# Reordering of the ScalarE loop body: transposed-probability copies and the layer-1 query/key copies out of PSUM

A Trainium2 kernel in raw Bass, reviewed for correctness before it was run.

## The reference

~~~python
import numpy as np
import jax
import jax.numpy as jnp
def _softmax(x, axis=-1):
    return jax.nn.softmax(x, axis=axis)
def _gelu(x):
    return jax.nn.gelu(x, approximate=True)
def _silu(x):
    return jax.nn.silu(x)
def _sigmoid(x):
    return jax.nn.sigmoid(x)
def _layernorm(x, axis=-1, eps=1e-05):
    m = jnp.mean(x, axis=axis, keepdims=True)
    v = jnp.var(x, axis=axis, keepdims=True)
    return (x - m) / jnp.sqrt(v + eps)
def _scatter_add(tgt, idx, src, axis=0):
    return tgt.at[idx].add(src)
def _segment_sum(src, seg, n):
    return jax.ops.segment_sum(src, seg, n)
kernel_name = 'mk_conv_seq_d2_conv_nchw512_r4_6c5825'
def setup_inputs(seed: int=0):
    np.random.seed(seed)
    _w = jnp.asarray
    def _rec_inputs():
        import jax
        import jax.numpy as jnp
        _gk = jax.random.key(seed)
        x = -0.0003929 + 0.9999 * jax.random.normal(jax.random.fold_in(_gk, 1), (32, 128, 32, 32), jnp.float32)
        return x
    x = _rec_inputs()
    def _L0_conv_setup():
        import jax, jax.numpy as jnp
        import numpy as np
        GROUPS = 32
        EPS = 1e-05
        def _group_norm(x, w, b):
            B, C, H, W = x.shape
            xg = x.reshape(B, GROUPS, C // GROUPS, H, W)
            mean = xg.mean(axis=(2, 3, 4), keepdims=True)
            var = xg.var(axis=(2, 3, 4), keepdims=True)
            xg = (xg - mean) * jax.lax.rsqrt(var + EPS)
            return xg.reshape(B, C, H, W) * w[None, :, None, None] + b[None, :, None, None]
        key = jax.random.key(seed)
        ks = jax.random.split(key, 7)
        B, C, H, W = (32, 128, 32, 32)
        x = jax.random.normal(ks[0], (B, C, H, W), dtype=jnp.float32)
        gn_w = jnp.ones((C,), dtype=jnp.float32)
        gn_b = jnp.zeros((C,), dtype=jnp.float32)
        qkv_w = jax.random.normal(ks[1], (3 * C, C), dtype=jnp.float32) * C ** (-0.5)
        qkv_b = jax.random.normal(ks[2], (3 * C,), dtype=jnp.float32) * 0.02
        proj_w = jax.random.normal(ks[3], (C, C), dtype=jnp.float32) * C ** (-0.5)
        proj_b = jax.random.normal(ks[4], (C,), dtype=jnp.float32) * 0.02
        return {'x': x, 'gn_w': gn_w, 'gn_b': gn_b, 'qkv_w': qkv_w, 'qkv_b': qkv_b, 'proj_w': proj_w, 'proj_b': proj_b}
    _L0_conv_all = _L0_conv_setup()
    _L0_conv_in = {k: v for k, v in _L0_conv_all.items() if k in ('gn_w', 'gn_b', 'qkv_w', 'qkv_b', 'proj_w', 'proj_b')}
    del _L0_conv_all
    def _L1_conv_setup():
        import jax, jax.numpy as jnp
        import numpy as np
        B, C, H, W = (4, 128, 16, 16)
        CQK = C // 8
        key = jax.random.key(seed)
        ks = jax.random.split(key, 8)
        s = 0.05
        return {'x': jax.random.normal(ks[0], (B, C, H, W), dtype=jnp.float32), 'Wq': jax.random.normal(ks[1], (CQK, C), dtype=jnp.float32) * s, 'bq': jax.random.normal(ks[2], (CQK,), dtype=jnp.float32) * s, 'Wk': jax.random.normal(ks[3], (CQK, C), dtype=jnp.float32) * s, 'bk': jax.random.normal(ks[4], (CQK,), dtype=jnp.float32) * s, 'Wv': jax.random.normal(ks[5], (C, C), dtype=jnp.float32) * s, 'bv': jax.random.normal(ks[6], (C,), dtype=jnp.float32) * s, 'gamma': jax.random.normal(ks[7], (1,), dtype=jnp.float32)}
    _L1_conv_all = _L1_conv_setup()
    _L1_conv_in = {k: v for k, v in _L1_conv_all.items() if k in ('Wq', 'bq', 'Wk', 'bk', 'Wv', 'bv', 'gamma')}
    del _L1_conv_all
    return {'x': x, 'L0_conv_gn_w': _L0_conv_in['gn_w'], 'L0_conv_gn_b': _L0_conv_in['gn_b'], 'L0_conv_qkv_w': _L0_conv_in['qkv_w'], 'L0_conv_qkv_b': _L0_conv_in['qkv_b'], 'L0_conv_proj_w': _L0_conv_in['proj_w'], 'L0_conv_proj_b': _L0_conv_in['proj_b'], 'L1_conv_Wq': _L1_conv_in['Wq'], 'L1_conv_bq': _L1_conv_in['bq'], 'L1_conv_Wk': _L1_conv_in['Wk'], 'L1_conv_bk': _L1_conv_in['bk'], 'L1_conv_Wv': _L1_conv_in['Wv'], 'L1_conv_bv': _L1_conv_in['bv'], 'L1_conv_gamma': _L1_conv_in['gamma']}
def reference(x, L0_conv_gn_w, L0_conv_gn_b, L0_conv_qkv_w, L0_conv_qkv_b, L0_conv_proj_w, L0_conv_proj_b, L1_conv_Wq, L1_conv_bq, L1_conv_Wk, L1_conv_bk, L1_conv_Wv, L1_conv_bv, L1_conv_gamma):
    import jax
    import jax.numpy as jnp
    def _L0_conv_ref(x, gn_w, gn_b, qkv_w, qkv_b, proj_w, proj_b):
        import jax, jax.numpy as jnp
        import numpy as np
        GROUPS = 32
        EPS = 1e-05
        def _group_norm(x, w, b):
            B, C, H, W = x.shape
            xg = x.reshape(B, GROUPS, C // GROUPS, H, W)
            mean = xg.mean(axis=(2, 3, 4), keepdims=True)
            var = xg.var(axis=(2, 3, 4), keepdims=True)
            xg = (xg - mean) * jax.lax.rsqrt(var + EPS)
            return xg.reshape(B, C, H, W) * w[None, :, None, None] + b[None, :, None, None]
        B, C, H, W = x.shape
        h = _group_norm(x, gn_w, gn_b).reshape(B, C, H * W)
        qkv = jnp.einsum('oc,bcn->bon', qkv_w, h) + qkv_b[None, :, None]
        q, k, v = jnp.split(qkv, 3, axis=1)
        scale = C ** (-0.5)
        attn = jax.nn.softmax(jnp.einsum('bcn,bcm->bnm', q, k) * scale, axis=-1)
        h = jnp.einsum('bcm,bnm->bcn', v, attn)
        h = jnp.einsum('oc,bcn->bon', proj_w, h) + proj_b[None, :, None]
        return x + h.reshape(B, C, H, W)
    def _L1_conv_ref(x, Wq, bq, Wk, bk, Wv, bv, gamma):
        import jax, jax.numpy as jnp
        import numpy as np
        B, C, H, W = (4, 128, 16, 16)
        CQK = C // 8
        b, c, h, w = x.shape
        hw = h * w
        q = jnp.einsum('bchw,dc->bdhw', x, Wq) + bq[None, :, None, None]
        k = jnp.einsum('bchw,dc->bdhw', x, Wk) + bk[None, :, None, None]
        v = jnp.einsum('bchw,dc->bdhw', x, Wv) + bv[None, :, None, None]
        q = q.reshape(b, -1, hw)
        k = k.reshape(b, -1, hw)
        v = v.reshape(b, -1, hw)
        attn = jax.nn.softmax(jnp.einsum('bdi,bdj->bij', q, k), axis=-1)
        out = jnp.einsum('bcj,bij->bci', v, attn).reshape(b, c, h, w)
        return gamma[0] * out + x
    def _gn(v, G=32, eps=1e-05):
        B_, C_, H_, W_ = v.shape
        g = v.reshape(B_, G, C_ // G, H_, W_)
        m = jnp.mean(g, axis=(2, 3, 4), keepdims=True)
        s = jnp.var(g, axis=(2, 3, 4), keepdims=True)
        return ((g - m) / jnp.sqrt(s + eps)).reshape(v.shape)
    def _ln_c(v, eps=1e-06):
        m = jnp.mean(v, axis=1, keepdims=True)
        s = jnp.var(v, axis=1, keepdims=True)
        return (v - m) / jnp.sqrt(s + eps)
    def _ln_t(v, eps=1e-05):
        m = jnp.mean(v, axis=-1, keepdims=True)
        s = jnp.var(v, axis=-1, keepdims=True)
        return (v - m) / jnp.sqrt(s + eps)
    def _to_tokens(v):
        B_, C_, H_, W_ = v.shape
        return v.reshape(B_, C_, H_ * W_).transpose(0, 2, 1)
    def _from_tokens(t, like):
        B_, C_, H_, W_ = like.shape
        return t.transpose(0, 2, 1).reshape(B_, C_, H_, W_)
    x = _L0_conv_ref(x, L0_conv_gn_w, L0_conv_gn_b, L0_conv_qkv_w, L0_conv_qkv_b, L0_conv_proj_w, L0_conv_proj_b)
    x = _L1_conv_ref(x, L1_conv_Wq, L1_conv_bq, L1_conv_Wk, L1_conv_bk, L1_conv_Wv, L1_conv_bv, L1_conv_gamma)
    return x
_drawn_inputs = setup_inputs
def setup_inputs(seed=0):
    import zlib
    import numpy as np
    out = dict(_drawn_inputs(seed))
    spreads = {'L0_conv_gn_w': (1.0, 0.2), 'L0_conv_gn_b': (0.0, 0.1)}
    factors = {'L0_conv_proj_b': 2.794,
     'L1_conv_Wq': 8.0,
     'L1_conv_bq': 8.0,
     'L1_conv_Wk': 8.0,
     'L1_conv_bk': 8.0,
     'L1_conv_Wv': 8.0,
     'L1_conv_bv': 8.0}
    for name, (base, spread) in spreads.items():
        noise = np.random.default_rng([zlib.crc32(name.encode()), seed]).standard_normal(out[name].shape)
        drawn = base * np.exp(spread * noise) if base else spread * noise
        out[name] = jnp.asarray(drawn.astype(out[name].dtype))
    for name, factor in factors.items():
        out[name] = (out[name] * factor).astype(out[name].dtype)
    return out
~~~

## The kernel before

This version passed the check below.

Parts that the change does not touch are left out, as marked.

~~~python
from contextlib import ExitStack
import concourse.bass as bass
from concourse import mybir
F32 = mybir.dt.float32
F16 = mybir.dt.float16
ALU = mybir.AluOpType
ACT = mybir.ActivationFunctionType
AX = mybir.AxisListType
IMAGES = 32
C = 128
N = 1024
HALF = 512
TILES = N // C
PER_HALF = TILES // 2
CQK = C // 8
GROUP = C // 32
EPS = 1e-5
W_UP = 64.0
P_UP = 4096.0
STACK = 96
BN = 6
class Image:
# ... lines 23 to 38 left out
def build(nc, x, gn_w, gn_b, qkv_w, qkv_b, proj_w, proj_b, Wq, bq, Wk, bk, Wv, bv, gamma, out):
    ctx = ExitStack()
    with ctx:
        def sb(name, shape, dt=F32):
            return ctx.enter_context(nc.sbuf_tensor(name, shape, dt))
        def sem(name):
            return ctx.enter_context(nc.semaphore(name))
# ... lines 46 to 95 left out
        scores = [ctx.enter_context(nc.psum_tensor(f"scores{l}", [C, N], F32)) for l in range(2)]
        turned = [ctx.enter_context(nc.psum_tensor(f"turned{l}", [C, HALF], F32)) for l in range(2)]
        side = [ctx.enter_context(nc.psum_tensor(f"side{l}", [C, HALF], F32)) for l in range(2)]
# ... lines 99 to 142 left out
        GN_STEPS = 10
        SETUP_DVE_ALL = 15
        V_PLACES = ((4, 0), (4, 1))
        QK_PLACES = ((5, 0), (5, 1), (6, 0), (7, 0))
        N_LOADS = 16
        K_SIDE, Q_SIDE = 1, 0
# ... lines 149 to 197 left out
        def _(pool):
            nc.gpsimd.memset(b1_qk[:, :], 0.0).then_inc(zeroed, 1)
            nc.gpsimd.memset(w1_qk_t[:, :], 0.0).then_inc(consts_made, 1)
            nc.gpsimd.memset(ident[:, :], 0.0).then_inc(consts_made, 1)
            nc.gpsimd.memset(group_mean[:, :], 1.0 / GROUP).then_inc(consts_made, 1)
            pool.wait_ge(consts_made, 3)
            nc.gpsimd.affine_select(out=ident[:, :], in_=ident[:, :], compare_op=ALU.not_equal, fill=1.0,
                                    base=0, pattern=[[-1, C]], channel_multiplier=1).then_inc(consts_made, 1)
            gm = group_mean[:, :].rearrange("p (g e) -> p g e", e=GROUP)
            nc.gpsimd.affine_select(out=gm, in_=gm, compare_op=ALU.is_ge, fill=0.0, base=0,
                                    pattern=[[-GROUP, C // GROUP], [0, GROUP]],
                                    channel_multiplier=1).then_inc(consts_made, 1)
            nc.gpsimd.memset(minus_half[:, :], -0.5).then_inc(consts_made, 1)
            pool.wait_ge(consts_made, 6)
            nc.gpsimd.affine_select(out=gm, in_=gm, compare_op=ALU.is_ge, fill=0.0, base=GROUP - 1,
                                    pattern=[[GROUP, C // GROUP], [0, GROUP]],
                                    channel_multiplier=-1).then_inc(consts_made, 1)
            def stand_apart():
                pool.sem_inc(waited, 1)
            def normalise(layer, it, k):
                im, t = tile_of(layer, it, k)
                if no_tile(layer, im, t):
                    return
                pool.wait_ge(inverted[layer], im.n * TILES + t + 1)
                stand_apart()
                nc.gpsimd.tensor_scalar(prob[layer][:, t % 2, :], prob[layer][:, t % 2, :],
                                        rinv[layer][:, t:t + 1], P_UP, ALU.mult,
                                        ALU.mult).then_inc(normed[layer], 1)
            def gn_rsqrt(im):
                pool.wait_ge(gn_dve, im.n * GN_STEPS + 7)
                nc.gpsimd.tensor_tensor(gs[:, 3:4], gs[:, 6:7], minus_half[:, :],
                                        ALU.pow).then_inc(gn_root, 1)
            def h_full(im):
                pool.wait_ge(gn_dve, im.n * GN_STEPS + GN_STEPS)
                if not (isinstance(im.n, int) and im.n == 0):
                    pool.wait_ge(h_tail_done, im.n)
                stand_apart()
                nc.gpsimd.tensor_scalar(h32[:, :], x_raw[:, :], gs[:, 4:5], gs[:, 5:6], ALU.mult,
                                        ALU.add).then_inc(h32_done, 1)
            def h_tail_out(im):
                pool.wait_ge(h_head_done, im.n + 1)
                pool.wait_ge(h32_done, im.n + 1)
                nc.gpsimd.tensor_tensor(h_tail[:, im.p, :], h32[:, :], h_head[:, im.p, :],
                                        ALU.subtract).then_inc(h_tail_done, 1)
            def y_out(im, h):
                cols = slice(h * HALF, (h + 1) * HALF)
                pool.wait_ge(y_scaled, im.n * 2 + h + 1)
                pool.wait_ge(x1_biased, im.n + 1)
                nc.gpsimd.tensor_tensor(y[:, h, :], y[:, h, :], x1[:, im.p, cols],
                                        ALU.add).then_inc(y_done, 1)
            def x1_bias(im):
                pool.wait_ge(v1_made, im.n * 2 + 2)
                stand_apart()
                nc.gpsimd.tensor_scalar(x1[:, im.p, :], x1[:, im.p, :], gam_bv[:, 0:1], 1.0,
                                        ALU.add, ALU.mult).then_inc(x1_biased, 1)
            def x_bias(im):
                pool.wait_ge(x_loaded[im.p], im.pair * 16 + 16)
                stand_apart()
                if isinstance(im.n, int) and im.n == 0:
                    pool.wait_ge(setup_dve, SETUP_DVE_ALL)
                if not (isinstance(im.n, int) and im.n < 2):
                    pool.wait_ge(x1_done, im.n * 2 - 2)
                    stand_apart()
                nc.gpsimd.tensor_scalar(xb[:, im.p, :], x_raw[:, :], bias0[:, 0:1], 1.0, ALU.add,
                                        ALU.mult).then_inc(x_biased, 1)
            def qk_split(im, j):
                s, h = (K_SIDE, K_SIDE, Q_SIDE, Q_SIDE)[j], j % 2
                pool.wait_ge(qk_out, im.n * 4 + j + 1)
                stand_apart()
                nc.gpsimd.tensor_scalar(qk_head[:, im.p, s, h * HALF:(h + 1) * HALF], qk32[:, s, h, :],
                                        1.0, 0.0, ALU.mult, ALU.add).then_inc(qk_headed, 1)
                if isinstance(im.n, int) and im.n == 0:
                    return
                pool.wait_ge(qk_headed, im.n * 4 + j + 1)
                nc.gpsimd.tensor_tensor(qk_tail[:, im.p, s, h * HALF:(h + 1) * HALF], qk32[:, s, h, :],
                                        qk_head[:, im.p, s, h * HALF:(h + 1) * HALF],
                                        ALU.subtract).then_inc(qk_tailed, 1)
            def body(it):
                nxt, l0, l1 = it.before(-1), it.before(1), it.before(2)
                for k in range(8):
                    if k == 4 and not skip(nxt):
                        h_tail_out(nxt)
                    if k == 6 and not skip(nxt):
                        qk_split(nxt, 1)
                    normalise(0, it, k)
                    normalise(1, it, k)
                    if k in (5, 6, 7) and not skip(nxt):
                        qk_split(nxt, (0, 2, 3)[k - 5])
                    if k == 0 and not skip(it.before(3)):
                        y_out(it.before(3), 1)
                    if k == 2 and not skip(l1):
                        x1_bias(l1)
                    if k == 7 and last(it):
                        y_out(l1, 1)
                    if k == 2 and not skip(nxt):
                        gn_rsqrt(nxt)
                    if k == 3 and not skip(nxt):
                        h_full(nxt)
                        x_bias(nxt)
                    if k == 4 and not skip(l1):
                        y_out(l1, 0)
            first = Image(0, 0)
            gn_rsqrt(first)
            h_full(first)
            h_tail_out(first)
            x_bias(first)
            for j in range(4):
                qk_split(first, j)
            every_iteration(pool, body)
            x1_bias(Image(IMAGES // 2 - 1, 1))
            for h in range(2):
                y_out(Image(IMAGES // 2 - 1, 1), h)
        @block.scalar
        def _(act):
            def exponent(layer, it, k):
                im, t = tile_of(layer, it, k)
                if no_tile(layer, im, t):
                    return
                act.wait_ge(maxed[layer], im.n * TILES + t + 1)
                if not (isinstance(im.n, int) and im.n * TILES + t < 2):
                    act.wait_ge(transposed[layer], (im.n * TILES + t - 1) * 2)
                nc.scalar.activation(prob[layer][:, t % 2, :], scores[layer][:, :], ACT.Exp,
                                     bias=nmax[layer][:, t:t + 1], scale=1.0,
                                     accum_out=rsum[layer][:, t:t + 1]).then_inc(exped[layer], 1)
            def pt_head_out(layer, it, k, h):
                im, t = previous_tile(layer, it, k)
                if no_tile(layer, im, t):
                    return
                act.wait_ge(transposed[layer], im.n * 16 + t * 2 + h + 1)
                at = (t % PER_HALF) * C
                nc.scalar.activation(
                    pt_head[layer][:, t // PER_HALF, PER_HALF * h:PER_HALF * (h + 1), at:at + C],
                    turned[layer][:, :].rearrange("p (j n) -> p j n", n=C), ACT.Copy
                ).then_inc(pt_headed[layer], 1)
            def qk_copy_out(im, j):
                s, h = (K_SIDE, K_SIDE, Q_SIDE, Q_SIDE)[j], j % 2
                act.wait_ge(qk_made, im.n * 4 + j + 1)
                if not (isinstance(im.n, int) and im.n == 0):
                    act.wait_ge(qk_tailed, im.n * 4 + j - 3)
                elif j == 0:
                    act.wait_ge(setup_dve, 5)
                src = side[qk_bank(im, j)][:, :]
                bias, scale = (b_q, C ** -0.5 / W_UP) if s == Q_SIDE else (b_k, 1.0 / W_UP)
                nc.scalar.activation(qk32[:, s, h, :], src, ACT.Identity, bias=bias[:, 0:1],
                                     scale=scale).then_inc(qk_out, 1)
            def qk1_head_out(im, h, keys):
                cols = slice(h * HALF, (h + 1) * HALF)
                act.wait_ge(qk1_made, im.n * 2 + h + 1)
                if not (isinstance(im.n, int) and im.n < 2):
                    act.wait_ge(scored[1], im.n * TILES - TILES)
                moves = (((64, 96), (64, 96)), ((0, 32), (64, 96))) if keys else (((0, 64), (0, 64)),)
                for into, out_of in moves:
                    nc.scalar.activation(qk1[into[0]:into[1], im.p, K_SIDE if keys else Q_SIDE, cols],
                                         side[0][out_of[0]:out_of[1], :], ACT.Identity,
                                         bias=b1_qk[out_of[0]:out_of[1], 0:1],
                                         scale=1.0).then_inc(qk1_headed, 1)
            def h_head_out(im):
                act.wait_ge(gn_dve, im.n * GN_STEPS + GN_STEPS)
                if not (isinstance(im.n, int) and im.n < 2):
                    act.wait_ge(v_made, im.n * 2 - 2)
                nc.scalar.activation(h_head[:, im.p, :], x_raw[:, :], ACT.Identity, bias=gs[:, 5:6],
                                     scale=gs[:, 4:5]).then_inc(h_head_done, 1)
            def y_scale(im, h):
                lane = 0 if isinstance(im.n, int) and im.n * 2 + h + 1 == IMAGES * 2 else 1
                act.wait_ge(attended[lane], im.n * 2 + h + (2 if lane == 0 else 1))
                if not (isinstance(im.n, int) and im.n == 0):
                    act.wait_ge(y_stored[h], im.n * 16)
                nc.scalar.activation(y[:, h, :], side[lane][:, :], ACT.Copy,
                                     scale=gam_down[:, 0:1]).then_inc(y_scaled, 1)
            def v_head_out(im, h):
                act.wait_ge(v_made, im.n * 2 + h + 1)
                nc.scalar.activation(v_head[:, PER_HALF * h:PER_HALF * (h + 1), :],
                                     side[0][:, :].rearrange("p (t c) -> p t c", c=C), ACT.Copy,
                                     scale=1.0 / W_UP).then_inc(v_headed, 1)
            def v1_head_out(im, h):
                act.wait_ge(v1_made, im.n * 2 + h + 1)
                nc.scalar.activation(v1_head[:, PER_HALF * h:PER_HALF * (h + 1), :],
                                     side[1][:, :].rearrange("p (t c) -> p t c", c=C),
                                     ACT.Copy).then_inc(v1_headed, 1)
            def extra(it, k, place):
                nxt, l0, l1 = it.before(-1), it.before(1), it.before(2)
                if k in (0, 3) and place == 0 and not skip(l0):
                    qk1_head_out(l0, k // 3, keys=False)
                    if k == 0:
                        qk1_head_out(l0, 0, keys=True)
                if k == 1 and not skip(l1):
                    v1_head_out(l1, place)
                if k == 7 and last(it):
                    v1_head_out(l0, place)
                if (k, place) in V_PLACES and not skip(it):
                    v_head_out(it, V_PLACES.index((k, place)))
                if (k, place) in QK_PLACES and not skip(nxt):
                    qk_copy_out(nxt, QK_PLACES.index((k, place)))
            def body(it):
                for k in range(8):
                    pt_head_out(0, it, k, 0)
                    extra(it, k, 0)
                    pt_head_out(1, it, k, 0)
                    exponent(0, it, k)
                    pt_head_out(0, it, k, 1)
                    if k == 3 and not skip(it.before(1)):
                        qk1_head_out(it.before(1), 1, keys=True)
                    exponent(1, it, k)
                    extra(it, k, 1)
                    pt_head_out(1, it, k, 1)
                    if k == 0 and not skip(it.before(3)):
                        y_scale(it.before(3), 1)
                    if k == 3 and not skip(it.before(-1)):
                        h_head_out(it.before(-1))
                    if k == 4 and not skip(it.before(2)):
                        y_scale(it.before(2), 0)
                    if k == 6 and last(it):
                        y_scale(it.before(2), 1)
            col = lambda v: v.rearrange("(p a) -> p a", a=1)
            act.dma_start(gnw[:, :], col(gn_w)).then_inc(gn_loaded, 16)
            act.dma_start(gnb[:, :], col(gn_b)).then_inc(gn_loaded, 16)
            for dst, src in ((b_q, col(qkv_b[0:C])), (b_k, col(qkv_b[C:2 * C])),
                             (b_v, col(qkv_b[2 * C:3 * C])), (b_proj, col(proj_b)), (b1_v, col(bv)),
                             (gam, col(gamma).partition_broadcast(C))):
                act.dma_start(dst[:, :], src).then_inc(setup_loaded, 16)
            h_head_out(Image(0, 0))
            for j in range(4):
                qk_copy_out(Image(0, 0), j)
            act.wait_ge(setup_loaded, 16 * N_LOADS)
            every_iteration(act, body)
            end = Image(IMAGES // 2, 1)
            for h in range(2):
                for lane in range(2):
                    pt_head_out(lane, end, 0, h)
            for h in range(2):
                y_scale(end.before(2), h)
        @block.vector
        def _(dve):
            def row_max(layer, it, k):
                im, t = tile_of(layer, it, k)
                if no_tile(layer, im, t):
                    return
                dve.wait_ge(scored[layer], im.n * TILES + t + 1)
                nc.vector.reduce_max(nmax[layer][:, t:t + 1], scores[layer][:, :], AX.X,
                                     negate=True).then_inc(maxed[layer], 1)
            def invert(layer, it, k):
                im, t = tile_of(layer, it, k)
                if no_tile(layer, im, t):
                    return
                dve.wait_ge(exped[layer], im.n * TILES + t + 1)
                nc.vector.reciprocal(rinv[layer][:, t:t + 1],
                                     rsum[layer][:, t:t + 1]).then_inc(inverted[layer], 1)
            def pt_tail_out(layer, it, k, h):
                im, t = previous_tile(layer, it, k)
                if no_tile(layer, im, t):
                    return
                dve.wait_ge(pt_headed[layer], im.n * 16 + t * 2 + h + 1)
                at = (t % PER_HALF) * C
                part = (slice(None), t // PER_HALF, slice(PER_HALF * h, PER_HALF * (h + 1)),
                        slice(at, at + C))
                nc.vector.tensor_tensor(pt_tail[layer][part],
                                        turned[layer][:, :].rearrange("p (j n) -> p j n", n=C),
                                        pt_head[layer][part], ALU.subtract).then_inc(pt_tailed[layer], 1)
            def gn_first(im, h):
                s = im.n * GN_STEPS
                if h == 0:
                    dve.wait_ge(x_loaded[im.p], im.pair * 16 + 16)
                    if not (isinstance(im.n, int) and im.n == 0):
                        dve.wait_ge(h32_done, im.n)
                        dve.wait_ge(h_head_done, im.n)
                nc.vector.bn_stats(stats[:, h, :], x_raw[:, h * HALF:(h + 1) * HALF]).then_inc(gn_dve, 1)
                if h == 1:
                    dve.wait_ge(gn_dve, s + 2)
                    dve.sem_inc(waited_dve, 1)
                    nc.vector.bn_aggr(mv[:, :], stats[:, :, :]).then_inc(gn_dve, 1)
            def gn_second(im, step):
                s = im.n * GN_STEPS
                if step == 0:
                    dve.wait_ge(gn_dve, s + 3)
                    dve.wait_ge(gn_pe, im.n * 2 + 1)
                    op = nc.vector.tensor_copy(gs[:, 0:1], side[1][:, 0:1])
                elif step == 1:
                    dve.wait_ge(gn_dve, s + 4)
                    op = nc.vector.tensor_tensor(gs[:, 1:2], mv[:, 0:1], gs[:, 0:1], ALU.subtract)
                else:
                    dve.wait_ge(gn_dve, s + 5)
                    op = nc.vector.tensor_scalar(gs[:, 2:3], gs[:, 1:2], gs[:, 1:2], mv[:, 1:2],
                                                 ALU.mult, ALU.add)
                op.then_inc(gn_dve, 1)
            def gn_third(im):
                dve.wait_ge(gn_pe, im.n * 2 + 2)
                nc.vector.tensor_scalar(gs[:, 6:7], side[1][:, 1:2], EPS, 1.0, ALU.add,
                                        ALU.mult).then_inc(gn_dve, 1)
            def gn_fourth(im, step):
                s = im.n * GN_STEPS
                if step == 0:
                    dve.wait_ge(gn_root, im.n + 1)
                    op = nc.vector.tensor_tensor(gs[:, 4:5], gs[:, 3:4], gnw[:, :], ALU.mult)
                elif step == 1:
                    dve.wait_ge(gn_dve, s + 8)
                    op = nc.vector.tensor_tensor(gs[:, 7:8], gs[:, 0:1], gs[:, 4:5], ALU.mult)
                else:
                    dve.wait_ge(gn_dve, s + 9)
                    op = nc.vector.tensor_tensor(gs[:, 5:6], gnb[:, 0:1], gs[:, 7:8], ALU.subtract)
                op.then_inc(gn_dve, 1)
            def qk1_tail_out(im, h):
                cols = slice(h * HALF, (h + 1) * HALF)
                dve.wait_ge(qk1_headed, im.n * 6 + h * 3 + 3)
                nc.vector.scalar_tensor_tensor(out=qk1[64:96, im.p, Q_SIDE, cols], in0=side[0][0:32, :],
                                               scalar=b1_qk[0:32, 0:1], in1=qk1[0:32, im.p, Q_SIDE, cols],
                                               op0=ALU.add, op1=ALU.subtract)
                nc.vector.scalar_tensor_tensor(out=qk1[32:64, im.p, K_SIDE, cols],
                                               in0=side[0][64:96, :], scalar=b1_qk[64:96, 0:1],
                                               in1=qk1[64:96, im.p, K_SIDE, cols], op0=ALU.add,
                                               op1=ALU.subtract).then_inc(qk1_tailed, 1)
            def v_tail_out(im, h):
                dve.wait_ge(v_headed, im.n * 2 + h + 1)
                part = (slice(None), slice(PER_HALF * h, PER_HALF * (h + 1)), slice(None))
                nc.vector.scalar_tensor_tensor(out=v_tail[part],
                                               in0=side[0][:, :].rearrange("p (t c) -> p t c", c=C),
                                               scalar=1.0 / W_UP, in1=v_head[part], op0=ALU.mult,
                                               op1=ALU.subtract).then_inc(v_tailed, 1)
            def v1_tail_out(im, h):
                dve.wait_ge(v1_headed, im.n * 2 + h + 1)
                part = (slice(None), slice(PER_HALF * h, PER_HALF * (h + 1)), slice(None))
                nc.vector.tensor_tensor(v1_tail[part], side[1][:, :].rearrange("p (t c) -> p t c", c=C),
                                        v1_head[part], ALU.subtract).then_inc(v1_tailed, 1)
            def x1_out(im, h):
                cols = slice(h * HALF, (h + 1) * HALF)
                dve.wait_ge(attended[0], im.n * 2 + h + 1)
                dve.wait_ge(x_biased, im.n + 1)
                if not (isinstance(im.n, int) and im.n < 2):
                    dve.wait_ge(y_done, (im.n - 2) * 2 + h + 1)
                nc.vector.scalar_tensor_tensor(out=x1[:, im.p, cols], in0=side[0][:, :], scalar=1.0 / P_UP,
                                               in1=xb[:, im.p, cols], op0=ALU.mult,
                                               op1=ALU.add).then_inc(x1_done, 1)
            gn_first(Image(0, 0), 0)
            gn_first(Image(0, 0), 1)
            for step in range(3):
                gn_second(Image(0, 0), step)
            gn_third(Image(0, 0))
            dve.wait_ge(gn_loaded, 32)
            for step in range(3):
                gn_fourth(Image(0, 0), step)
            dve.wait_ge(setup_loaded, 16 * N_LOADS)
            for j in range(2):
                dve.wait_ge(setup_pe, 4)
                nc.vector.tensor_scalar(w_head[:, j, :], scores[0][:, j * C:(j + 1) * C], W_UP, 1.0,
                                        ALU.mult, ALU.mult).then_inc(setup_dve, 1)
                dve.wait_ge(setup_dve, 2 * j + 1)
                nc.vector.scalar_tensor_tensor(out=w_tail[:, j, :], in0=scores[0][:, j * C:(j + 1) * C],
                                               scalar=W_UP, in1=w_head[:, j, :], op0=ALU.mult,
                                               op1=ALU.subtract).then_inc(setup_dve, 1)
            nc.vector.tensor_scalar(b_q[:, :], b_q[:, :], C ** -0.5, 1.0, ALU.mult, ALU.mult).then_inc(setup_dve, 1)
            nc.vector.tensor_copy(w_vproj_t[:, :], scores[0][:, 2 * C:3 * C]).then_inc(setup_dve, 1)
            nc.vector.tensor_copy(w1_v_t[:, :], scores[0][:, 3 * C:4 * C]).then_inc(setup_dve, 1)
            dve.wait_ge(setup_pe, 5)
            dve.wait_ge(consts_made, 1)
            for r, s in ((0, 0), (32, 0), (64, 1)):
                nc.vector.tensor_copy(w1_qk_t[:, r:r + CQK],
                                      scores[1][:, s * CQK:(s + 1) * CQK]).then_inc(setup_dve, 1)
            dve.wait_ge(setup_pe, 6)
            nc.vector.tensor_scalar(w_head[:, 2, :], scores[1][:, 2 * C:3 * C], W_UP, 1.0,
                                    ALU.mult, ALU.mult).then_inc(setup_dve, 1)
            dve.wait_ge(setup_dve, 11)
            nc.vector.scalar_tensor_tensor(out=w_tail[:, 2, :], in0=scores[1][:, 2 * C:3 * C],
                                           scalar=W_UP, in1=w_head[:, 2, :], op0=ALU.mult,
                                           op1=ALU.subtract).then_inc(setup_dve, 1)
            dve.wait_ge(setup_pe, 7)
            nc.vector.tensor_tensor(bias0[:, :], scores[1][:, C:C + 1], b_proj[:, :], ALU.add).then_inc(setup_dve, 1)
            nc.vector.tensor_scalar(gam_down[:, :], gam[:, :], 1.0 / P_UP, 1.0, ALU.mult, ALU.mult).then_inc(setup_dve, 1)
            nc.vector.tensor_tensor(gam_bv[:, :], gam[:, :], b1_v[:, :], ALU.mult).then_inc(setup_dve, 1)
            def extra(it, k, place):
                nxt, l0, l1 = it.before(-1), it.before(1), it.before(2)
                if k == 1 and not skip(l1):
                    v1_tail_out(l1, place)
                if k == 7 and last(it):
                    v1_tail_out(l0, place)
                if (k, place) in V_PLACES and not skip(it):
                    v_tail_out(it, V_PLACES.index((k, place)))
            def gn_step(it, k, step):
                if k == 2 and not skip(it.before(-1)):
                    gn_second(it.before(-1), step)
                if k == 3 and not skip(it.before(-1)):
                    gn_fourth(it.before(-1), step)
            def body(it):
                nxt, l0 = it.before(-1), it.before(1)
                for k in range(8):
                    row_max(0, it, k)
                    pt_tail_out(0, it, k, 0)
                    gn_step(it, k, 0)
                    row_max(1, it, k)
                    gn_step(it, k, 1)
                    pt_tail_out(1, it, k, 0)
                    gn_step(it, k, 2)
                    extra(it, k, 0)
                    invert(0, it, k)
                    pt_tail_out(0, it, k, 1)
                    if k in (0, 3) and not skip(l0):
                        qk1_tail_out(l0, k // 3)
                    invert(1, it, k)
                    extra(it, k, 1)
                    if k == 2 and not skip(l0):
                        x1_out(l0, 1)
                    if k == 6 and not skip(it):
                        x1_out(it, 0)
                    pt_tail_out(1, it, k, 1)
                    if k in (5, 7) and not skip(it.before(-2)):
                        gn_first(it.before(-2), k // 6)
                    if k == 2 and not skip(nxt):
# ... lines 603 to 618 left out
        def _(pe):
            mm = nc.tensor.matmul
            def split_product(dst, a_head, a_tail, b_head, b_tail, start=True, stop=True):
                mm(dst, a_head, b_head, start=start, stop=False)
                mm(dst, a_head, b_tail, start=False, stop=False)
                return mm(dst, a_tail, b_head, start=False, stop=stop)
            def score(layer, it, k):
# ... lines 626 to 632 left out
                if layer == 0 and last(im):
                    im, rows = im.before(1), slice((t + PER_HALF) * C, (t + PER_HALF + 1) * C)
                    layer_1 = True
                else:
                    layer_1 = layer == 1
# ... lines 638 to 645 left out
                else:
                    if t == 0:
                        pe.wait_ge(qk1_tailed, im.n * 2 + 2)
                    for h in range(2):
                        cols = slice(h * HALF, (h + 1) * HALF)
                        done = mm(scores[layer][:, cols], qk1[0:STACK, im.p, Q_SIDE, rows],
                                  qk1[0:STACK, im.p, K_SIDE, cols], start=True, stop=True)
                done.then_inc(scored[layer], 1)
            def transpose_half(layer, it, k, h):
# ... lines 655 to 724 left out
            def qk1_project(im, h):
# ... lines 726 to 728 left out
                mm(side[0][0:STACK, :], w1_qk_t[:, :], x1[:, im.p, h * HALF:(h + 1) * HALF],
                   start=True, stop=True).then_inc(qk1_made, 1)
            def v1_project(im, h):
                if h == 0:
# ... lines 733 to 736 left out
                for j in range(PER_HALF):
                    rows = slice((PER_HALF * h + j) * C, (PER_HALF * h + j + 1) * C)
                    done = mm(side[1][:, j * C:(j + 1) * C], x1[:, im.p, rows], w1_v_t[:, :],
                              start=True, stop=True)
                done.then_inc(v1_made, 1)
            def gn_product(im, step):
# ... lines 743 to 747 left out
                else:
                    pe.wait_ge(gn_dve, im.n * GN_STEPS + 6)
                    src = gs[:, 2:3]
                mm(side[1][:, step:step + 1], group_mean[:, :], src, start=True,
                   stop=True).then_inc(gn_pe, 1)
            pe.wait_ge(consts_made, 7)
            gn_product(Image(0, 0), 0)
# ... lines 755 to 762 left out
            pe.wait_ge(setup_dve, 10)
            mm(scores[1][:, 2 * C:3 * C], w_qkv[:, 2, :], w_vproj_t[:, :], start=True, stop=True).then_inc(setup_pe, 1)
            pe.wait_ge(setup_dve, 12)
            mm(scores[1][:, C:C + 1], w_vproj_t[:, :], b_v[:, :], start=True, stop=True).then_inc(setup_pe, 1)
            pe.wait_ge(setup_dve, SETUP_DVE_ALL)
            for j in range(4):
# ... lines 769 to 820 left out
_INS = ['x', 'L0_conv_gn_w', 'L0_conv_gn_b', 'L0_conv_qkv_w', 'L0_conv_qkv_b', 'L0_conv_proj_w',
        'L0_conv_proj_b', 'L1_conv_Wq', 'L1_conv_bq', 'L1_conv_Wk', 'L1_conv_bk', 'L1_conv_Wv',
        'L1_conv_bv', 'L1_conv_gamma']
def kernel(**inputs):
# ... lines 825 to 830 left out
    for name in _INS:
        a = _np.ascontiguousarray(inputs[name])
        arrays[f"in_{name}_dram"] = a
        args.append(nc.dram_tensor(f"in_{name}_dram", a.shape, _mybir.dt.from_np(a.dtype), kind="ExternalInput").ap())
    out = nc.dram_tensor("out_dram", inputs['x'].shape, _mybir.dt.float32, kind="ExternalOutput").ap()
# ... lines 836 to 839 left out
~~~

## The change

The change tightens the order of work in ScalarE's per-tile loop. The copy of layer 1's second transposed half (`pt_head_out(1, it, k, 1)`) now comes directly after `exponent(1, it, k)`, ahead of the second slot of extra copies, so that the `turned[1]` bank is handed on sooner. The layer-1 query/key copies are left to the slots in `extra`, without a placement of their own between the two exponentials.

~~~diff
--- before.py
+++ after.py
@@ -394,13 +394,11 @@
                     extra(it, k, 0)
                     pt_head_out(1, it, k, 0)
                     exponent(0, it, k)
                     pt_head_out(0, it, k, 1)
-                    if k == 3 and not skip(it.before(1)):
-                        qk1_head_out(it.before(1), 1, keys=True)
                     exponent(1, it, k)
+                    pt_head_out(1, it, k, 1)
                     extra(it, k, 1)
-                    pt_head_out(1, it, k, 1)
                     if k == 0 and not skip(it.before(3)):
                         y_scale(it.before(3), 1)
                     if k == 3 and not skip(it.before(-1)):
                         h_head_out(it.before(-1))
~~~

## The check

The check is the build for the chip, then a run in the instruction-level simulator with its race detector on. The run must end, and the outputs must be finite and agree with the reference within bounds. The ways it can end:

A. it passes
B. a data race: two accesses to the same memory (SBUF, PSUM or DRAM) that nothing orders, a PSUM bank conflict among them
C. a semaphore race: a wait that different increments can meet, or an increment or clear that is not ordered with a wait and can change what the wait sees
D. deadlock or hang: instructions wait on each other for ever, whether the build finds the cycle, the simulator stops, or the run times out
E. NaN or inf turns up in an output or on the way
F. wrong values: finite, but they differ from the reference by more than the check allows
G. a read of memory that was never written or still holds another tile's data, or an access out of bounds
H. the build refuses the kernel: no space, an operand or instruction that the hardware rules do not allow, or a check of the builder such as low-precision accumulation
I. the chip stops the program with an error

## The review, before the run

The change touches ScalarE's program order only. Two things need checking: that every producer which left its old place still exists, and that the new order of `pt_head_out` and `extra` closes no cycle.

**Semaphore `qk1_headed` (least trusted).** ScalarE is its only visible producer, in `qk1_head_out`. With `keys=False` the `moves` tuple has one entry, which gives one increment. With `keys=True` it has two entries, which give two.

The consumer is VectorE's `qk1_tail_out`: `dve.wait_ge(qk1_headed, im.n * 6 + h * 3 + 3)`. It needs three increments per half and six per image.

Calls left after the change, all in `extra`:
- k=0, place 0: `qk1_head_out(l0, k // 3, keys=False)` gives +1, and under `if k == 0:` `qk1_head_out(l0, 0, keys=True)` gives +2. Half 0 has its three.
- k=3, place 0: `qk1_head_out(l0, 1, keys=False)` gives +1. The `if k == 0:` guard excludes keys here.

The removed lines held the only call `qk1_head_out(it.before(1), 1, keys=True)`. Nothing in `extra` or elsewhere in the scalar block replaces it. An image now yields 4 increments, not 6.

**Trace, iteration 1, where `l0` is image 0.** At k=0 the count reaches 3 and `qk1_tail_out(l0, 0)` passes. At k=3 ScalarE brings it to 4. VectorE reaches `qk1_tail_out(l0, 1)` and waits for 0·6+3+3 = 6.

**Can a later increment rescue the wait?** The next one is at k=0 of iteration 2. To get there ScalarE must pass `exponent(0, it, 4)`, which waits on `maxed[0]` for tile 4 of image 1. VectorE issues that `row_max(0, it, 4)` only after `qk1_tail_out(l0, 1)` in its in-order program.

The h=1 `pt_tail_out` of layer 0 at k=3 comes before the stuck wait, but every VectorE operation of k=4 comes after it. ScalarE therefore stops in k=4 and VectorE in k=3. GpSimd's `normalise` and TensorE's scores then starve behind them. The wait is never met.

**Data behind the missing call.** `qk1[64:96, p, K_SIDE, 512:1024]` and `qk1[0:32, p, K_SIDE, 512:1024]` would never be written. VectorE reads the first of these only after the stuck wait. TensorE's layer-1 score needs `pe.wait_ge(qk1_tailed, im.n * 2 + 2)`, and that count stays at 1. No read of unwritten bytes happens first.

**Moved `pt_head_out(1, it, k, 1)`.** It keeps its own wait on `transposed[1]`, and VectorE's `pt_tail_out` still waits on `pt_headed[1]`. The two halves of layer 1 stay in order on ScalarE, so the `pt_headed` counts are unchanged.

The second-slot copies (`v1_head_out`, `v_head_out`, `qk_copy_out`) keep their waits on `v1_made`, `v_made` and `qk_made`. A cycle would need TensorE to hold back the layer-1 transpose until a place-1 copy is done. TensorE's order is partly not shown, so this is a lesser doubt, and its failure would also be a hang.

**Early iterations.** Iteration 0 has no `l0` and no layer-1 tile, so the removed call was skipped and the moved call returns through `no_tile`. Behaviour there is as before. No new race can arise before iteration 1 reaches k=3.

**PSUM bank `side[0]`.** VectorE's release of it through `qk1_tailed` is withheld, not given early, so no bank conflict results.

**Shapes, dtypes, numerics and capacity.** No instruction's operands change and no buffer is added. The build has nothing new to refuse.

Chances: A 2%, B 1%, C 1%, D 93%, E 0.5%, F 1%, G 1%, H 0.3%, I 0.2%.

Forecast: D.

## The result

The version deadlocked.

~~~text
DeadlockException: Deadlock detected!
simulate(): machine quiescent with 53 timeline(s) still parked — deadlock:
  core 0 I-1203: parked on SemWait { wait: SyncWait { sync_type: semaphore, id: 123, ant_name: Some("v_made"), wait_mode: sem_ge_imm, wait_value: Some(3), wait_reg: None }, receive_overhead_ns: 8 }
  core 0 I-1205: parked on DeviceAcquire { device: Engine { engine: Activation, component: WAIT_STAGE }, role: OTHER, parts: DeviceParts { mask: 65535, mode: 0 } }
  core 0 I-2837: parked on SemWait { wait: SyncWait { sync_type: semaphore, id: 127, ant_name: Some("qk1_headed"), wait_mode: sem_ge_imm, wait_value: Some(6), wait_reg: None }, receive_overhead_ns: 7 }
  core 0 I-2838: parked on DeviceAcquire { device: Engine { engine: DVE, component: WAIT_STAGE }, role: OTHER, parts: DeviceParts { mask: 65535, mode: 0 } }
  core 0 I-2840: parked on DeviceAcquire { device: Engine { engine: DVE, component: WAIT_STAGE }, role: OTHER, parts: DeviceParts { mask: 65535, mode: 0 } }
  core 0 I-2842: parked on DeviceAcquire { device: Engine { engine: DVE, component: WAIT_STAGE }, role: OTHER, parts: DeviceParts { mask: 65535, mode: 0 } }
  core 0 I-2844: parked on DeviceAcquire { device: Engine { engine: DVE, component: WAIT_STAGE }, role: OTHER, parts: DeviceParts { mask: 65535, mode: 0 } }
  core 0 I-2846: parked on DeviceAcquire { device: Engine { engine: DVE, component: WAIT_STAGE }, role: OTHER, parts: DeviceParts { mask: 65535, mode: 0 } }
  core 0 I-2848: parked on DeviceAcquire { device: Engine { engine: DVE, component: WAIT_STAGE }, role: OTHER, parts: DeviceParts { mask: 65535, mode: 0 } }
  core 0 I-2850: parked on DeviceAcquire { device: Engine { engine: DVE, component: WAIT_STAGE }, role: OTHER, parts: DeviceParts { mask: 65535, mode: 0 } }
  core 0 I-2852: parked on DeviceAcquire { device: Engine { engine: DVE, component: WAIT_STAGE }, role: OTHER, parts: DeviceParts { mask: 65535, mode: 0 } }
  core 0 I-2860: parked on DeviceAcquire { device: Engine { engine: DVE, component: ISSUE_QUEUE }, role: OTHER, parts: DeviceParts { mask: 65535, mode: 0 } }
  core 0 I-312: parked on SemWait { wait: SyncWait { sync_type: semaphore, id: 142, ant_name: Some("inverted0"), wait_mode: sem_ge_imm, wait_value: Some(13), wait_reg: None }, receive_overhead_ns: 8 }
  core 0 I-4722: parked on DeviceAcquire { device: Engine { engine: PE, component: WAIT_STAGE }, role: OTHER, parts: DeviceParts { mask: 65535, mode: 0 } }
  core 0 I-4722: parked on SemWait { wait: SyncWait { sync_type: semaphore, id: 1
~~~

## The repair

A later version passed the same check. Against the failing version:

~~~diff
--- before.py
+++ after.py
@@ -287,18 +287,19 @@
                         y_out(it.before(3), 1)
                     if k == 2 and not skip(l1):
                         x1_bias(l1)
                     if k == 7 and last(it):
                         y_out(l1, 1)
                     if k == 2 and not skip(nxt):
                         gn_rsqrt(nxt)
                     if k == 3 and not skip(nxt):
                         h_full(nxt)
+                    if k == 4 and not skip(nxt):
                         x_bias(nxt)
                     if k == 4 and not skip(l1):
                         y_out(l1, 0)
             first = Image(0, 0)
             gn_rsqrt(first)
             h_full(first)
             h_tail_out(first)
             x_bias(first)
             for j in range(4):
@@ -389,21 +390,23 @@
                 if (k, place) in QK_PLACES and not skip(nxt):
                     qk_copy_out(nxt, QK_PLACES.index((k, place)))
             def body(it):
                 for k in range(8):
                     pt_head_out(0, it, k, 0)
                     extra(it, k, 0)
                     pt_head_out(1, it, k, 0)
                     exponent(0, it, k)
                     pt_head_out(0, it, k, 1)
+                    if k == 3 and not skip(it.before(1)):
+                        qk1_head_out(it.before(1), 1, keys=True)
                     exponent(1, it, k)
+                    extra(it, k, 1)
                     pt_head_out(1, it, k, 1)
-                    extra(it, k, 1)
                     if k == 0 and not skip(it.before(3)):
                         y_scale(it.before(3), 1)
                     if k == 3 and not skip(it.before(-1)):
                         h_head_out(it.before(-1))
                     if k == 4 and not skip(it.before(2)):
                         y_scale(it.before(2), 0)
                     if k == 6 and last(it):
                         y_scale(it.before(2), 1)
             col = lambda v: v.rearrange("(p a) -> p a", a=1)
~~~

## Which parts matter

Each of these was run through the same check:

- only the part of the repair at lines 296 to 296 (from `x_bias(nxt)`) of the failing version: deadlocked, as before
- only the part of the repair at lines 398 to 400 (from `exponent(1, it, k)`) of the failing version: passed the check

## Why

The fault is the removal of these two ScalarE lines:

`if k == 3 and not skip(it.before(1)):`
`qk1_head_out(it.before(1), 1, keys=True)`

They held the only call with `keys=True` for half 1. `extra` makes the `keys=False` call at k=0 and k=3, but its `keys=True` call sits under `if k == 0:` with half 0.

Count `qk1_headed` for image 0. At k=0 of the trip whose `it` is image 1, ScalarE adds 1 (`keys=False`) and 2 (`keys=True`, two entries in `moves`), which makes 3. At k=3 it adds 1, which makes 4.

VectorE's `qk1_tail_out(l0, k // 3)` at k=3 waits for `im.n * 6 + h * 3 + 3`. For image 0 and h=1 that is 6. The message shows I-2837 parked on `qk1_headed` with `wait_value: Some(6)`, and only n=0, h=1 gives 6.

Code order explains the other parked instructions.

- VectorE stands at k=3, after `invert(0, it, 3)` and before everything of k=4. The entries parked on the DVE `WAIT_STAGE` and `ISSUE_QUEUE` are queued on that engine.
- The `inverted0` wait for 13 fits `im.n * TILES + t + 1` only with n=1, t=4. It is GpSimd's `normalise` for tile 4 of image 1. Its producer is `invert(0, it, k)` at k=4, which VectorE reaches only after the stuck wait. GpSimd waits for VectorE.
- The `v_made` wait for 3 is `v_head_out` for image 1, h=0: `im.n * 2 + h + 1`. The wait in `h_head_out` asks for an even number. By `V_PLACES` it runs in `extra(it, 4, 0)`, after `pt_head_out(0, it, 4, 0)` and before `exponent(0, it, 4)`. ScalarE waits there for TensorE.

The next increments of `qk1_headed` come at k=0 of the following trip, behind ScalarE's stop, so they never arrive. Had they arrived, the count would have gone from 4 to 7. That would have satisfied the wait for 6 without the keys of half 1 having been copied.

The TensorE entry for I-4722 is cut off at `id: 1`, and the lines that feed `v_made` are left out. What TensorE waits for is therefore not shown. A link through `side[0]` is plausible, because `qk1_project` writes that bank, `qk1_tail_out` reads it and `v_head_out` reads it later. The evidence does not settle it.

The repair has two parts, and the runs separate them. Moving `x_bias(nxt)` from k=3 to k=4 in GpSimd's loop still deadlocked when run alone, and the other part passed without it, so it is neither enough nor needed to cure this fault. The part at lines 398 to 400 passed alone. It restores the `qk1_head_out` call and puts `extra(it, k, 1)` back before `pt_head_out(1, it, k, 1)`.

The restored call mends the count. It adds the two missing increments, which makes six per image, and it writes the two key slices of half 1 that those increments announce.

The order swap inside that part was not tested by itself. Restoring the call while leaving `pt_head_out(1, it, k, 1)` first is not run, so whether that order is safe, or would hang by another route, is open. Undoing the swap without the call is not run either, but by the count it leaves the total at 4 and the wait at 6.

## On a chip

The fault would hang a chip too: the two missing increments are in no shown program, and the next ones lie behind ScalarE's wait on `maxed[0]` in `exponent(0, it, 4)`, which VectorE feeds only after the stuck wait, whatever the timing. The Trainium skill, page "Debugging Trainium Hangs", names an unsatisfiable set of semaphore waits as a cause of kernel hangs. No chip run is shown.

## The review in hindsight

The review chose D and was right. The deciding step was to list every remaining call of `qk1_head_out`, multiply by the entries in `moves`, and set the total against the wait: "An image now yields 4 increments, not 6." It also predicted the exact wait that the tool printed, `qk1_headed` at 6 for image 0, half 1.

One detail was left out, though nothing in that step was wrong. To show that no later increment comes, it said ScalarE "must pass `exponent(0, it, 4)`, which waits on `maxed[0]`". The run shows ScalarE stopped a little earlier in the same k, on `v_made` at 3. `V_PLACES` contains `(4, 0)`, and `extra(it, k, 0)` comes before `exponent(0, it, k)`, so that wait was there to be listed. That it would block could not be read from the code, because the lines that feed `v_made` are left out. The step stands, since `exponent(0, it, 4)` would also have blocked.

On the moved `pt_head_out`, it kept a lesser doubt because TensorE's order is partly left out. No run settles that point on its own.

## What to carry to other kernels

When a change takes a call out of an engine's program, list every other call of that helper with its guards. Add up the increments per image and compare the sum with the consumer's wait formula. A helper that runs in several variants, as with `keys=True` and `keys=False` for two halves, can look covered while one combination has lost its only call. When a repair has several parts, run them separately: here one part was neither enough nor needed, and the part that cured the hang still bundles two edits.
